# A change to a kernel

A Trainium2 kernel in raw Bass for eight cores. Each change is traced through the code before it is run; then its result is given, and at the end why.

## The inputs

The reference program's inputs, by name, type and shape, before any split over the cores:

~~~text
x: float32 [8, 64, 512]
ctx_1024: float32 [8, 1024, 256]
L0_xattn_Wq: float32 [512, 2048]
L0_xattn_Wk: float32 [256, 2048]
L0_xattn_Wv: float32 [256, 2048]
L0_xattn_Wo: float32 [2048, 512]
L0_xattn_gq: float32 [128]
L0_xattn_gk: float32 [128]
L0_attn_W_in: float32 [512, 512]
L0_attn_W_gate: float32 [2048, 512]
L0_attn_b_gate: float32 [2048]
L0_attn_rms_w: float32 [128]
L0_attn_W_out: float32 [512, 512]
L0_ffn_attn_norm_w: float32 [512]
L0_ffn_q_w: float32 [2048, 512]
L0_ffn_k_w: float32 [512, 512]
L0_ffn_v_w: float32 [512, 512]
L0_ffn_o_w: float32 [512, 2048]
L0_ffn_q_norm_w: float32 [128]
L0_ffn_k_norm_w: float32 [128]
L0_ffn_ffn_norm_w: float32 [512]
L0_ffn_gate_w: float32 [8, 512]
L0_ffn_wg: float32 [8, 352, 512]
L0_ffn_wu: float32 [8, 352, 512]
L0_ffn_wd: float32 [8, 512, 352]
L1_xattn_Wq: float32 [512, 512]
L1_xattn_bq: float32 [512]
L1_xattn_Wk: float32 [256, 512]
L1_xattn_bk: float32 [512]
L1_xattn_Wv: float32 [256, 512]
L1_xattn_bv: float32 [512]
L1_xattn_Wkv_dca: float32 [256, 1024]
L1_xattn_bkv_dca: float32 [1024]
L1_xattn_qn_w: float32 [32]
L1_xattn_qn_b: float32 [32]
L1_xattn_kn_w: float32 [32]
L1_xattn_kn_b: float32 [32]
L1_xattn_kn_dca_w: float32 [32]
L1_xattn_kn_dca_b: float32 [32]
L1_xattn_Wo: float32 [512, 512]
L1_xattn_bo: float32 [512]
L1_attn_wq: float32 [512, 512]
L1_attn_bq: float32 [512]
L1_attn_wk: float32 [512, 512]
L1_attn_bk: float32 [512]
L1_attn_wv: float32 [512, 512]
L1_attn_bv: float32 [512]
L1_attn_wo: float32 [512, 512]
L1_attn_bo: float32 [512]
L1_ffn_ln_w: float32 [512]
L1_ffn_ln_b: float32 [512]
L1_ffn_W1: float32 [2048, 512]
L1_ffn_b1: float32 [2048]
L1_ffn_W2: float32 [512, 2048]
L1_ffn_b2: float32 [512]
~~~

## The kernel

This version passes the check below. Parts that the changes do not touch are left out, as marked.

~~~python
from contextlib import ExitStack
import concourse.bass as bass
import numpy as np
from concourse import mybir
F32 = mybir.dt.float32
F32R = mybir.dt.float32r
BF16 = mybir.dt.bfloat16
I32 = mybir.dt.int32
ALU = mybir.AluOpType
ACT = mybir.ActivationFunctionType
AX = mybir.AxisListType
CORES = 8
P = 128
T, D = 64, 512
FC = D // P
KEYS, C = 1024, 256
KT, CC = KEYS // P, C // P
H = 16
# ... lines 19 to 27 left out
NH = 4
# ... lines 29 to 35 stand in the diff
MXB = 32
ROUNDER = 1.5 * 2.0 ** 23
# ... lines 38 to 44 stand in the diff
    def __init__(self, sem):
# ... lines 46 to 50 left out
class Kit:
    def __init__(self, nc, dram):
        self.nc, self.dram = nc, dram
        self.buf, self.loaded = {}, {}
# ... lines 55 to 65 left out
    def ps(self, name, shape, ctx, dt=F32):
        return ctx.enter_context(self.nc.psum_tensor("ps_" + name, shape, dt))
    def load(self, sp, name, src=None, dst=None, as_name=None):
        key = as_name or name
        self.loaded[key] = self.nc.alloc_semaphore("loaded_" + key)
        sp.dma_start(self.buf[name][:] if dst is None else dst,
                     self.dram[name] if src is None else src).then_inc(self.loaded[key], 16)
    def arrived(self, eng, *names):
        for name in names:
            self.used.add(name)
            eng.wait_ge(self.loaded[name], 16)
def place(k, ctx, buffers):
    nc = k.nc
    base, top = -(-nc.sbuf_base // 64) * 64, nc.sbuf_top
    ctx.enter_context(nc.sbuf_tensor("sb_all", [P, (top - base) // 4 - 16], F32))
# ... lines 81 to 84 left out
        for name, _, _, first, last in sorted(buffers, key=order):
# ... lines 86 to 98 left out
        k.buf[name] = nc.alloc_sbuf_tensor_at("sb_" + name, list(shape), dt, offset=at_of[name])
def memory():
    return [
# ... lines 102 to 125 left out
        ("att0_zmax", [P, 2, 512], F32, B_ATT0, B_ATT0),
# ... lines 127 to 133 stand in the diff
        ("cell_rows", [P, 2, 512], F32, B_CELL, B_CELL),
        ("l0a_xp_rows", [P, DH], F32, B_CELL, B_CELL),
        ("l0a_xp", [P, FC, T], F32, B_CELL, B_CELL),
        ("l0a_gates", [P, 4, NH, T], F32, B_CELL, B_CELL),
# ... lines 138 to 145 stand in the diff
        ("l0f_hidden", [T, D], F32, B_CAUSAL, B_CAUSAL),
        ("l0f_qk", [P, H + G, T], F32, B_CAUSAL, B_CAUSAL),
# ... lines 148 to 158 left out
        ("l0f_route_small", [P, 4], F32, B_EXPERTS, B_EXPERTS),
        ("l0f_before", [P, E, E], F32, B_CAUSAL, B_EXPERTS),
# ... lines 161 to 169 stand in the diff
        ("l1f_w2T", [P, 4 * FC, D], BF16, B_EXPERTS, B_MX),
        ("l1f_ident", [P, P], BF16, B_EXPERTS, B_MX),
# ... lines 172 to 237 left out
def shared_rooms(k):
# ... lines 239 to 250 left out
    spaces = [b[f"wqk_room{i}"][:] for i in range(2)]
    b["l0f_wqk"] = [spaces[f // 2][:, (f % 2) * 2560:(f % 2 + 1) * 2560] for f in range(FC)]
    for i, space in enumerate(spaces):
# ... lines 254 to 264 stand in the diff
    b["l1x_bq"] = spaces[0][:, 4096:4096 + DH]
    b["l1x_ctx_rep"] = spaces[0][:, 4352:4608].rearrange("p (c h n) -> p c h n", c=CC, h=8)
    b["l0x_wkT"] = b["l0x_fold_room"][:].rearrange("p (h n) -> p h n", h=H)
    b["l0a_w_in"], b["l0a_w_out"] = [b["l0x_fold_room"][:, i * 2048:(i + 1) * 2048].rearrange("p (f n) -> p f n", f=FC) for i in range(2)]
def wait(eng, sem, value):
    if value > 0:
        eng.wait_ge(sem, value)
def rsqrt(k, dve, y, v, t):
    nv, link = k.nc.vector, k.dve.link
# ... lines 274 to 289 left out
    nv, link = k.nc.vector, k.dve.link
# ... lines 291 to 304 left out
    nv, link = k.nc.vector, k.dve.link
# ... lines 306 to 317 left out
def products(pe, out, pairs):
    for n, (lhsT, rhs) in enumerate(pairs):
        last = pe.matmul(out, lhsT, rhs, start=(n == 0), stop=(n == len(pairs) - 1))
    return last
def split_pairs(a, b):
    return [(a[0], b[0]), (a[0], b[1]), (a[1], b[0])]
def keep_warm(k, pe, bank, n):
    ident = k.buf["ident"][:]
    for _ in range(n):
        pe.matmul(bank[:, 0:2 * P], ident, ident.unsqueeze(1).to_broadcast([P, 2, P]), start=True, stop=True)
def tokens_to_features(k, pe, out, xn):
    for f in range(FC):
        last = pe.transpose(out[:, f * T:(f + 1) * T], xn[:, f * P:(f + 1) * P], k.buf["ident"][0:T, 0:T])
# ... lines 331 to 333 left out
        for half in range(2):
# ... lines 335 to 341 left out
    for half in range(2):
        last = nv.tensor_tensor(x[:, half * DH:(half + 1) * DH], x[:, half * DH:(half + 1) * DH], bank[half * T:(half + 1) * T, 0:DH], ALU.add)
# ... lines 344 to 346 left out
        last = pe.transpose(out[:, i * P:(i + 1) * P], rows[:, i * P:(i + 1) * P], k.buf["ident"][:])
# ... lines 348 to 352 left out
def attend0_block(k):
    nc, b = k.nc, k.buf
    with ExitStack() as ctx:
        ps = k.ps("att0", [P, 8, 512], ctx)
        ps_x, ps_q, ps_qT = ps[:, 4, :], ps[:, 4:6, :], ps[:, 6:8, :]
# ... lines 358 to 360 left out
        S = lambda what: k.sem("att0_" + what)
# ... lines 362 to 367 left out
        scores_done, scaled, maxed, top_turned, top_ready, top_read, spread = (
            S("scores_done"), S("scaled"), S("maxed"), S("top_turned"), S("top_ready"), S("top_read"), S("spread"))
# ... lines 370 to 372 left out
        z, zmax, top, rk = b["att0_z"], b["att0_zmax"], b["att0_top"], b["rk0"]
# ... lines 374 to 379 left out
        def slot(half, t):
            return ps[:, 4 + t % 4, :] if half == 0 else ps[:, t % 2, :]
# ... lines 382 to 388 left out
                def load(*names):
                    for name in names:
                        k.load(sp, name, dst=b[name])
# ... lines 392 to 456 left out
                def spread_max(half):
                    pe.wait_ge(top_ready, half + 1)
                    for i in range(4):
                        last = pe.matmul(ps_max[half][:, i * P:(i + 1) * P], top[:, half, i:i + 1].to_broadcast([P, P]), b["ident"][:], start=True, stop=True)
                    last.then_inc(spread, 1)
# ... lines 462 to 575 left out
                    nv.tensor_tensor(tl[:, q], b["ctxT"][:, q], th[:, q].bitcast(F32), ALU.subtract).then_inc(ctx_split, 1)
# ... lines 577 to 600 left out
                def lower(half, t):
                    if t == 0:
                        dve.wait_ge(spread, half + 1)
                    nv.tensor_tensor(z[:, half, t, :], z[:, half, t, :], ps_max[half], ALU.subtract).then_inc(lowered, 1)
# ... lines 605 to 656 left out
def cell_block(k):
    nc, b = k.nc, k.buf
    with ExitStack() as ctx:
# ... lines 660 to 662 left out
        ps_x = k.ps("l0a_xT", [P, 512], ctx)
        ps_ms = k.ps("l0a_ms", [P, 512], ctx)
        ps_warm = k.ps("cell_warm", [P, 512], ctx)
        S = lambda what: k.sem("cell_" + what)
        values_done, values_stored, values_turned, heads_ready, out_done = (
# ... lines 668 to 674 left out
        with nc.Block() as block:
            @block.sync
            def _(sp):
                for name in ("l1x_wk", "l1x_bk", "l0f_aux", "l0f_gate_w"):
                    k.load(sp, name)
                for i in range(2):
# ... lines 681 to 691 stand in the diff
            @block.tensor
            def _(pe):
                k.arrived(pe, "l0x_wv")
                for n in range(2):
# ... lines 696 to 702 left out
                    last.then_inc(values_done, 1)
                for n in range(2):
                    pe.wait_ge(values_stored, n + 1)
# ... lines 706 to 811 left out
def load_expert(k, sp, e):
    slot = e % SLOTS
    k.load(sp, "l0f_up", k.dram["l0f_up"][e], k.buf[f"l0f_up{slot}"][:], f"up{e}")
    k.load(sp, "l0f_down", k.dram["l0f_down"][e], k.buf[f"l0f_down{slot}"][:], f"down{e}")
def load_part(k, sp, i):
    k.load(sp, "l1f_part", k.dram["l1f_w"][i], k.buf[f"l1f_part{i % PART_SLOTS}"][:], f"part{i}")
def exponents(k, dve, i):
    nv, link = k.nc.vector, k.dve.link
# ... lines 820 to 824 left out
    link(dve, nv.tensor_scalar(top[:].bitcast(I32), top[:].bitcast(I32), 0x7F800000, None, ALU.bitwise_and))
# ... lines 826 to 831 stand in the diff
# ... lines 832 to 838 left out
def round_part(k, act, steps, i):
# ... lines 840 to 842 left out
    k.nc.scalar.activation(raw, raw, ACT.Identity, bias=rounders[:, 0:1]).then_inc(steps.shifted, 1)
    act.wait_ge(steps.shifted, i + 1)
    k.nc.scalar.activation(raw, raw, ACT.Relu, bias=rounders[:, 1:2], scale=-1.0).then_inc(steps.rounded, 1)
def causal_block(k, steps):
# ... lines 847 to 849 left out
    with ExitStack() as ctx:
        ps_q = k.ps("l0f_qk", [P, 3, 512], ctx)
        ps_v = k.ps("l0f_v", [P, 512], ctx)
        ps_r = k.ps("l0f_swapped", [P, 3, 512], ctx)
        ps_x = k.ps("l0f_x", [P, 512], ctx)
        S = lambda what: k.sem("l0f_" + what)
        const_ready, zeroed = S("const_ready"), S("const_zeroed")
        xn_ready, xT_done, xT_ready = S("xn_ready"), S("xT_done"), S("xT_ready")
        qk_done, stored, squared, qk_turned, scaled, v_done, v_ready, rooted = (
# ... lines 859 to 863 left out
# ... lines 864 to 869 stand in the diff
# ... lines 870 to 878 left out
# ... lines 879 to 893 stand in the diff
                swap, mask, before = b["l0f_swap"], b["l0f_mask"], b["l0f_before"]
# ... lines 895 to 898 left out
                ng.memset(before[:], 1.0).then_inc(zeroed, 1)
# ... lines 900 to 917 left out
                for i in range(2):
# ... lines 919 to 932 stand in the diff
                pe.wait_ge(dca_read, 1)
                for n, (first, last) in enumerate(parts):
# ... lines 935 to 937 left out
                for n, (first, last) in enumerate(parts):
                    pe.wait_ge(scaled, n + 1)
                    pe.wait_ge(squared, n + 1)
# ... lines 941 to 947 stand in the diff
# ... lines 948 to 950 left out
# ... lines 951 to 968 stand in the diff
                                     probT[:, 2 * g:2 * g + 2, :].rearrange("p a n -> p (a n)"), start=True, stop=True)
# ... lines 970 to 982 stand in the diff
                    for r in range(first, last):
                        done = activation(squares[:, r], ps_q[:, n, (r - first) * P:(r - first + 1) * P], ACT.Square, accum_out=root[:, 0, r:r + 1])
                    done.then_inc(squared, 1)
                act.wait_ge(v_done, 1)
# ... lines 987 to 1006 stand in the diff
# ... lines 1007 to 1013 left out
                nv.tensor_tensor(b["xT"][:], flat(ps_x), over(w_norm[0], T), ALU.mult).then_inc(xT_ready, 1)
# ... lines 1015 to 1017 left out
                link(dve, nv.tensor_tensor(key[:], ps_r[0:DCA, 2, :], b["l1x_bk_dca"][:], ALU.add))
# ... lines 1019 to 1061 left out
    nv, link = k.nc.vector, k.dve.link
    p, n = x.shape[0], x.shape[1]
    top, inverse = small[0:p, 0, 0:n], small[0:p, 1, 0:n]
    over = lambda v: v.unsqueeze(2).to_broadcast([p, n, MXB])
    link(dve, nv.tensor_reduce(top, x, AX.X, ALU.max, apply_absolute_value=True))
# ... lines 1067 to 1075 left out
def experts_block(k, steps):
    nc, b = k.nc, k.buf
    with ExitStack() as ctx:
        ps_u = k.ps("l0f_up", [P, 2, 512], ctx)
        ps_i = k.ps("l0f_innerT", [P, 512], ctx).rearrange("p (a n) -> p a n", a=2)
        ps_t = k.ps("l1f_scales", [P, 512], ctx)
        ps_d = k.ps("l0f_down", [P, 512], ctx)
        ps_w = k.ps("l1f_wT", [P, 4, 4, P], ctx, BF16)
        ps_l = k.ps("l0f_logits", [P, 512], ctx)
        S = lambda what: k.sem("moe_" + what)
        up_done, tanh_done, gated, inner_ready, inner_turned, innerT_ready, down_done = (
            S("up_done"), S("tanh_done"), S("gated"), S("inner_ready"), S("inner_turned"), S("innerT_ready"), S("down_done"))
# ... lines 1088 to 1094 stand in the diff
        ident16, w1T, w2T = b["l1f_ident"], b["l1f_w1T"], b["l1f_w2T"]
# ... lines 1096 to 1099 left out
        over = lambda v: v.unsqueeze(2).to_broadcast([P, PART // MXB, MXB])
        with nc.Block() as block:
            @block.sync
            def _(sp):
# ... lines 1104 to 1121 stand in the diff
                for i in range(2, PARTS):
# ... lines 1123 to 1127 left out
            def _(pe):
                def up(e):
                    k.arrived(pe, f"up{e}")
                    wait(pe, inner_ready, e - 1)
                    packed(pe, ps_u[:, e % 2, 0:I], b["l0f_h2T"], up_cols(e), FC, (0, I), I).then_inc(up_done, 1)
                def turn_inner(e):
                    pe.wait_ge(inner_ready, e + 1)
                    wait(pe, innerT_ready, e)
# ... lines 1136 to 1138 left out
                def down(e):
# ... lines 1140 to 1145 left out
                    last.then_inc(down_done, 1)
                def turn_part(i):
                    pe.wait_ge(part_done, i + 1)
                    wait(pe, stored, i)
                    for r in range(4):
                        for c in range(4):
                            dst = ps_w[:, c, r, :] if i < 4 else ps_w[:, r, c, :]
                            last = pe.transpose(dst, quant[i % 2][:, (4 * r + c) * P:(4 * r + c + 1) * P], ident16[:])
# ... lines 1154 to 1160 stand in the diff
                k.arrived(pe, "l0f_gate_w")
# ... lines 1162 to 1165 left out
                for e in range(E):
# ... lines 1167 to 1169 left out
                    if e + 2 < E:
                        up(e + 2)
# ... lines 1172 to 1181 stand in the diff
                def store_part(i):
                    act.wait_ge(turned, i + 1)
                    if i < 4:
                        dst, src = w1T[:, :, i * D:(i + 1) * D], ps_w[:].rearrange("p c r n -> p c (r n)")
                    else:
                        dst, src = w2T[:, :, (i - 4) * P:(i - 3) * P], ps_w[:].rearrange("p r c n -> p (r c) n")
                    activation(dst, src, ACT.Identity).then_inc(stored, 1)
                activation(ident16[:], b["ident"][:], ACT.Identity).then_inc(ident_copied, 1)
                def square_keys(t):
                    act.wait_ge(keys_stored, t + 1)
                    wait(act, keys_summed, t)
# ... lines 1193 to 1200 left out
                for e in range(E):
# ... lines 1202 to 1204 left out
                    wait(act, down_done, e - 1)
                    activation(innerT[:, e % 2], ps_i[0:IR, e % 2, 0:2 * P].rearrange("p (j n) -> p j n", j=2), ACT.Identity).then_inc(innerT_ready, 1)
# ... lines 1207 to 1210 left out
                    if e:
# ... lines 1212 to 1221 stand in the diff
                def finish(i):
                    dve.wait_ge(steps.rounded, i + 1)
                    wait(dve, scale_ready, i - 1)
                    wait(dve, turned, i - 1)
# ... lines 1226 to 1251 left out
                def store_keys(t):
                    dve.wait_ge(keys_done, t + 1)
                    nv.tensor_tensor(b["l1x_keys"][:, t, :], ps_l[:], b["l1x_bk"][:], ALU.add).then_inc(keys_stored, 1)
# ... lines 1255 to 1278 left out
                store_keys(KT - 1)
# ... lines 1280 to 1287 stand in the diff
    ss, rk = k.buf["l1x_ss"], k.buf["l1x_rk"]
# ... lines 1289 to 1295 left out
    nv, link = k.nc.vector, k.dve.link
# ... lines 1297 to 1309 left out
def attend1_block(k):
    nc, b = k.nc, k.buf
    with ExitStack() as ctx:
        ps = k.ps("l1x", [P, 8, 512], ctx)
        ps_q, ps_x, ps_dca, ps_d = ps[:, 2, :], ps[:, 3, :], ps[:, 6, :], ps[:, 7, :]
        ps_a, ps_top = ps[:, 0, :], ps[:, 2, :]
        ps_max = [ps[:, 3, :], ps[:, 4, :]]
# ... lines 1317 to 1327 stand in the diff
        dca_scores, dca_shifted, dca_exp, dca_prob, pT_done, pT_ready, d_done, own_ready = (
            S("dca_scores"), S("dca_shifted"), S("dca_exp"), S("dca_prob"), S("dca_pT_done"), S("dca_pT_ready"), S("d_done"), S("own_ready"))
        scores_done, copied, maxed, top_turned, top_read, top_ready, spread = (
            S("scores_done"), S("copied"), S("maxed"), S("top_turned"), S("top_read"), S("top_ready"), S("spread"))
        lowered, exp_done, values_done, added, sums_done = S("lowered"), S("exp_done"), S("values_done"), S("added"), S("sums_done")
        q, a, tmp, small, apart, prob = b["l1x_q"], b["l1x_a"], b["l1x_tmp"], b["l1x_small"], b["l1x_keys_apart"], b["l1x_prob"]
        keys, keyT, values, rows, z, zmax = b["l1x_keys"], b["l1x_keyT"], b["l1x_values"], b["l1x_rows_apart"], b["l1x_z"], b["l1x_zmax"]
# ... lines 1335 to 1342 stand in the diff
        def rows_part(j):
            part = slice(HD1 * j, HD1 * (j + 1))
            return halves_first(rows[part, :, j, :]), turned(ps_a[part])
        def slot(half, i):
            banks = score_banks[half]
            return ps[:, banks[i % len(banks)], :]
        with nc.Block() as block:
# ... lines 1350 to 1354 left out
            def _(pool):
# ... lines 1356 to 1365 left out
                for half, many in enumerate((KT, first_late)):
                    for i in range(1, many):
                        pool.wait_ge(exp_done, half * KT + i + 1)
                        wait(pool, added, half * (KT - 1) + i - 1)
                        first = z[:, half, order[0], :] if i == 1 else total[:, half, :]
# ... lines 1371 to 1380 stand in the diff
                        pe.wait_ge(normed, (t - KT // 2) // 2 + 1)
                    wait(pe, keyT_ready, i - 1)
                    turn(k, pe, ps[:, 4 + i % 2, :], keys[:, t, :], HC).then_inc(keyT_done, 1)
                def scores(half, i):
                    t, n = order[i], half * KT + i
# ... lines 1386 to 1393 stand in the diff
                    last.then_inc(scores_done, 1)
                def turn_max(half):
                    pe.wait_ge(maxed, (half + 1) * (KT - 1))
                    wait(pe, top_read, half)
                    turn(k, pe, ps_top, zmax[:, half, :], 4).then_inc(top_turned, 1)
                def spread_max(half):
                    pe.wait_ge(top_ready, half + 1)
                    for i in range(4):
                        last = pe.matmul(ps_max[half][:, cut(i)], top[:, half, i:i + 1].to_broadcast([P, P]), b["ident"][:], start=True, stop=True)
                    last.then_inc(spread, 1)
                def weigh(half, i):
# ... lines 1405 to 1411 left out
                    if i == KT - 1:
                        last.then_inc(values_done, 1)
# ... lines 1414 to 1420 left out
                tokens_to_features(k, pe, ps_x, b["xn"]).then_inc(xT_done, 1)
# ... lines 1422 to 1452 stand in the diff
                        for side in range(2):
                            last = pe.transpose(ps_dca[:, side * T:(side + 1) * T], prob[:, 8 * side:8 * side + 8, :].rearrange("p h n -> p (h n)"),
                                                b["ident"][0:T, 0:T])
# ... lines 1456 to 1462 stand in the diff
                        last.then_inc(d_done, 1)
# ... lines 1464 to 1468 left out
                for i in range(2, KT):
                    scores(1, i)
# ... lines 1471 to 1483 stand in the diff
                add_up(1, total[:, 1, :], False, True)
# ... lines 1485 to 1493 stand in the diff
                def copy_scores(half, i):
                    act.wait_ge(scores_done, half * KT + i + 1)
                    bias = mask[:, 0:1] if order[i] == 0 else 0.0
                    activation(z[:, half, order[i], :], slot(half, i), ACT.Identity, bias=bias).then_inc(copied, 1)
                def exponentials(half, i):
                    act.wait_ge(lowered, half * KT + i + 1)
# ... lines 1500 to 1509 stand in the diff
                    last = activation(*rows_part(j), ACT.Identity)
# ... lines 1511 to 1523 stand in the diff
                    if i == 5:
                        act.wait_ge(pT_done, 1)
                        activation(b["l1x_dca_pT"][:], ps_dca[:, 0:2 * T].rearrange("p (a n) -> p a n", a=2), ACT.Identity).then_inc(pT_ready, 1)
# ... lines 1527 to 1535 left out
            def _(dve):
# ... lines 1537 to 1540 left out
                def highest(half, i):
# ... lines 1542 to 1548 stand in the diff
                    dve.wait_ge(top_ready, half + 1)
                    dve.sem_inc(top_read, 1)
                def lower(half, i):
                    if i == 0:
                        dve.wait_ge(spread, half + 1)
                    nv.tensor_tensor(z[:, half, order[i], :], z[:, half, order[i], :], ps_max[half], ALU.subtract).then_inc(lowered, 1)
                def join(half):
                    dve.wait_ge(values_done, half + 1)
# ... lines 1557 to 1566 left out
                link(dve, nv.tensor_tensor(q[:], ps_q[:, 0:DH], b["l1x_bq"][:], ALU.add))
# ... lines 1568 to 1579 left out
                nv.tensor_tensor(by_head(b["l1x_dca_values"][:]), by_head(ps_dca), b["l1x_own"][:].unsqueeze(2).to_broadcast([P, H, HD1]),
                                 ALU.mult).then_inc(dv_ready, 1)
# ... lines 1582 to 1593 left out
                        nv.tensor_tensor(prob[:], prob[:], over(small[0:T, 3, :]), ALU.mult).then_inc(dca_prob, 1)
# ... lines 1595 to 1606 stand in the diff
                join(0)
                join(1)
def linear_block(k):
    nc, b = k.nc, k.buf
    VW = P + 4
    with ExitStack() as ctx:
        ps_o = k.ps("lin_o", [P, 512], ctx)
        ps_v = k.ps("lin_v", [P, 512], ctx)
        ps_d = k.ps("lin_d", [P, 512], ctx)
        ps_q = k.ps("lin_q", [P, 512], ctx)
        ps_x = k.ps("lin_x", [P, 512], ctx)
        ps_k = k.ps("lin_k", [P, 512], ctx)
        ps_kv = k.ps("lin_kv", [P, 2, 512], ctx)
        S = lambda what: k.sem("lin_" + what)
        out_done = S("out_done")
        xn_ready, xT_done, xT_ready = S("xn_ready"), S("xT_done"), S("xT_ready")
        k_done, v_done, q_done, k_biased, k_low, k_exp, keys_ready = S("k_done"), S("v_done"), S("q_done"), S("k_biased"), S("k_low"), S("k_exp"), S("keys_ready")
# ... lines 1624 to 1626 left out
        heads, keys, keys_exp, values, kv, rows = b["l1x_heads"], b["l1a_keys"], b["l1a_keys_exp"], b["l1a_values"], b["l1a_kv"], b["l1a_rows"]
# ... lines 1628 to 1727 left out
def mx_block(k):
    nc, b = k.nc, k.buf
    with ExitStack() as ctx:
# ... lines 1731 to 1735 left out
        S = lambda what: k.sem("l1f_" + what)
# ... lines 1737 to 1923 left out
    dram = {name: nc.dram_tensor("in_" + name, a.shape, mybir.dt.from_np(a.dtype), kind="ExternalInput").ap()
            for name, a in {**shared, **own[0]}.items()}
# ... lines 1926 to 1930 left out
~~~

## The check

Each version is built for the chip and then run in the instruction-level simulator with its race detector on. The run must end, and the outputs must be finite and agree with the reference within bounds. A version can fail by a data race, a semaphore race, a deadlock, NaN or inf, wrong values, a read of memory that it has not written, or a refusal by the build. The simulator fills memory that was never written with NaN and refuses most reads of bytes that still belong to an earlier tile.

## Change 1, to the kernel above

~~~diff
--- before.py
+++ after.py
@@ -29,7 +29,7 @@
 E, I = 8, 352
 IH = I // 2
 IC, IR = 4, I // 4
-SLOTS, EARLY = 5, 3
+SLOTS, EARLY = 4, 2
 DH = D // 2
 LOWEST = -3.0e38
 THIRD_ORDER = 3.0 / 8.0
@@ -38,7 +38,6 @@
 PARTS, PART = 8, 4 * D
 PART_SLOTS = 3
 HF = 4 * D // 2
-EARLY_VALUES = 2
 HC = H // 4
 (B_ATT0, B_CELL, B_CAUSAL, B_EXPERTS, B_ATT1, B_LINEAR, B_MX) = range(7)
 class Steps:
@@ -127,7 +126,7 @@
         ("att0_top", [P, 2, 4], F32, B_ATT0, B_ATT0),
         ("l0x_share", [P, PAIRS], F32, B_ATT0, B_CELL),
         ("means0", [P, CC, H, T], F32, B_ATT0, B_CELL),
-        ("ctxT1", [P, CC, KEYS], F32, B_EXPERTS, B_ATT1),
+        ("ctxT1", [P, CC, KEYS], F32, B_CELL, B_EXPERTS),
         ("l0x_heads", [P, H, T], F32, B_CELL, B_CELL),
         ("l0a_b_gate", [P, 4 * NH], F32, B_ATT0, B_CELL),
         ("l0a_rms_w", [P, 1], F32, B_ATT0, B_CELL),
@@ -138,8 +137,12 @@
         ("l0a_cell", [P, NH, T], F32, B_CELL, B_CELL),
         ("l0a_square", [P, NH, T], F32, B_CELL, B_CELL),
         ("l0a_ms", [T, 3, NH], F32, B_CELL, B_CELL),
-        ("wqk_room0", [P, 5120], F32, B_CELL, B_ATT1),
-        ("wqk_room1", [P, 5120], F32, B_CELL, B_ATT1),
+        ("wqk_room0", [P, 5120], F32, B_CELL, B_EXPERTS),
+        ("wqk_room1", [P, 5120], F32, B_CELL, B_EXPERTS),
+        ("l1x_values", [P, KT, D], F32, B_CAUSAL, B_ATT1),
+        ("l1x_wv", [P, CC, D], F32, B_CELL, B_CAUSAL),
+        ("l1x_ss", [P, KT, H], F32, B_EXPERTS, B_ATT1),
+        ("l1x_rk", [P, KT, H], F32, B_EXPERTS, B_ATT1),
         ("l0f_wv_room", [P, 2048], F32, B_CELL, B_EXPERTS),
         ("l0f_aux", [P, 2 * FC + 2 + 2 * T], F32, B_CELL, B_CAUSAL),
         ("l0f_gate_w", [P, FC, E], F32, B_CELL, B_EXPERTS),
@@ -161,9 +164,9 @@
         ("l0f_shares", [P, E], F32, B_EXPERTS, B_EXPERTS),
         ("l0f_inner", [P, 2, IH], F32, B_EXPERTS, B_EXPERTS),
         ("l0f_innerT", [IR, 2, 2, P], F32, B_EXPERTS, B_EXPERTS),
-    ] + [(f"l0f_up{i}", [P, FC, 2 * I], F32, B_CAUSAL if i else B_CELL, B_EXPERTS) for i in range(EARLY)
-    ] + [(f"l1f_part{i}", [P, PART], F32, B_CAUSAL, B_EXPERTS) for i in range(2)
-    ] + [(f"l0f_down{i}", [IR, IC, D], F32, B_CAUSAL if i else B_CELL, B_EXPERTS) for i in range(EARLY)
+    ] + [(f"up_room{i}", [P, FC * 2 * I], F32, B_CAUSAL, B_ATT1) for i in range(EARLY)
+    ] + [(f"l1f_part{i}", [P, PART], F32, B_EXPERTS if i else B_CAUSAL, B_EXPERTS) for i in (0, 2)
+    ] + [(f"l0f_down{i}", [IR, IC, D], F32, B_CAUSAL, B_EXPERTS) for i in range(EARLY)
     ] + [(f"l1f_part_q{i}", [P, PART], BF16, B_EXPERTS, B_EXPERTS) for i in range(2)
     ] + [(f"l1f_{what}{i}", [P, PART // MXB], F32, B_CAUSAL, B_EXPERTS) for i in range(2) for what in ("part_top", "part_inverse")] + [
         ("l1f_w1T", [P, FC, 4 * D], BF16, B_EXPERTS, B_MX),
@@ -254,11 +257,14 @@
         b[f"l0f_up{EARLY + i}"] = space[:, 0:2816].rearrange("p (f n) -> p f n", f=FC)
         b[f"l0f_down{EARLY + i}"] = space[0:IR, 2816:4864].rearrange("p (c n) -> p c n", c=IC)
     b["l0f_wv"] = b["l0f_wv_room"][:].rearrange("p (f n) -> p f n", f=FC)
-    b["l1f_part2"] = b["l0f_wv_room"][:]
-    b["l1x_wq"] = spaces[0][:, 0:2048].rearrange("p (f n) -> p f n", f=FC)
-    b["l1x_wv"], b["l1x_wdv"] = [spaces[0][:, i * 1024:(i + 1) * 1024].rearrange("p (c n) -> p c n", c=CC) for i in (2, 3)]
-    b["l1x_ss"], b["l1x_rk"] = [spaces[0][:, 4864 + i * KT * H:4864 + (i + 1) * KT * H].rearrange("p (t h) -> p t h", h=H) for i in range(2)]
-    b["l1x_values"] = spaces[1][:, 0:KT * D].rearrange("p (t n) -> p t n", n=D)
+    b["l1f_part1"] = b["l0f_wv_room"][:]
+    ups = [b[f"up_room{i}"][:] for i in range(EARLY)]
+    for i, up in enumerate(ups):
+        b[f"l0f_up{i}"] = up.rearrange("p (f n) -> p f n", f=FC)
+    b["l1x_wq"] = ups[0][:, 0:2048].rearrange("p (f n) -> p f n", f=FC)
+    b["l1x_bq"] = ups[0][:, 2048:2048 + DH]
+    b["l1x_ctx_rep"] = ups[0][:, 2304:2560].rearrange("p (c h n) -> p c h n", c=CC, h=8)
+    b["l1x_wdv"] = ups[1][:, 0:1024].rearrange("p (c n) -> p c n", c=CC)
     b["l0f_above"] = spaces[1][:, 4864:4992].rearrange("p (a e n) -> p a e n", a=2, e=E)
     b["l1x_rk_early"] = spaces[1][:, 4992:5120].rearrange("p (t h) -> p t h", h=H)
     b["l1x_rk_late"] = b["l1x_tmp"][:, 0:KT * H].rearrange("p (t h) -> p t h", h=H)
@@ -681,11 +687,13 @@
                     k.load(sp, "l0f_wqk", k.dram["l0f_wqk"][:, 2 * i:2 * i + 2, :],
                            b[f"wqk_room{i}"][:].rearrange("p (f n) -> p f n", f=2), f"l0f_wqk{i}")
                 k.load(sp, "l0f_wv", dst=b["l0f_wv"])
-                for name in ("l1x_ctx_dca", "l1x_wdk", "l1x_bk_dca", "l1x_norm_vecs"):
+                for name in ("l1x_ctx_dca", "l1x_wdk", "l1x_wv"):
+                    k.load(sp, name)
+                k.load(sp, "ctxT1", k.dram["ctxT"])
+                for name in ("l1x_bk_dca", "l1x_norm_vecs"):
                     k.load(sp, name)
                 sp.wait_ge(out_done, 1)
                 k.load(sp, "l0f_wo", dst=b["l0f_wo"])
-                load_expert(k, sp, 0)
             @block.gpsimd
             def _(pool):
                 k.clear_spent()
@@ -826,6 +834,8 @@
     return nv.tensor_scalar(inverse[:].bitcast(I32), top[:].bitcast(I32), -1.0, float(260 << 23), ALU.mult, ALU.add)
 def block_scale(k, i, out):
     return k.nc.vector.tensor_scalar(out, k.buf[f"l1f_part_top{i % 2}"][:], -2.0 ** -6, None, ALU.mult)
+def value_rows(k, pe, out, t):
+    return products(pe, out, [(k.buf["ctxT1"][:, c, t * P:(t + 1) * P], k.buf["l1x_wv"][:, c, :]) for c in range(CC)])
 class PartSteps:
     def __init__(self, k):
         self.rounders_ready, self.exps_ready, self.scaled, self.shifted, self.rounded = (
@@ -864,6 +874,8 @@
         dca_done, dca_read, dca_ready, dca_turned, apart_zeroed = (
             S("dca_done"), S("dca_read"), S("dca_ready"), S("dca_turned"), S("apart_zeroed"))
         dca_split = S("dca_split")
+        values_done, values_stored = S("l1x_values_done"), S("l1x_values_stored")
+        value_banks = [ps_v[:], ps_q[:, 2, :], ps_v[:], ps_v[:], ps_v[:], ps_q[:, 0, :], ps_q[:, 0, :], ps_q[:, 1, :]]
         key, apart = b["l1x_key"], b["l1x_keys_apart"]
         kd_w, kd_b = [b["l1x_norm_vecs"][0:DCA, i, :].unsqueeze(1).to_broadcast([DCA, H, HD1]) for i in (3, 4)]
         aux, root, prob, small = b["l0f_aux"], b["l0f_root"], b["l0f_prob"], b["l0f_small"]
@@ -879,15 +891,15 @@
         with nc.Block() as block:
             @block.sync
             def _(sp):
-                for e in range(1, EARLY):
+                load_part(k, sp, 0)
+                for e in range(EARLY):
                     load_expert(k, sp, e)
-                for i in range(2):
-                    load_part(k, sp, i)
                 sp.wait_ge(qk_done, 3)
-                for e in range(EARLY, SLOTS):
+                load_expert(k, sp, EARLY)
+                sp.wait_ge(v_done, 1)
+                load_part(k, sp, 1)
+                for e in range(EARLY + 1, SLOTS):
                     load_expert(k, sp, e)
-                sp.wait_ge(v_done, 1)
-                load_part(k, sp, 2)
             @block.gpsimd
             def _(pool):
                 ng = nc.gpsimd
@@ -919,14 +931,20 @@
                     scale_part(k, pool, steps, i)
             @block.tensor
             def _(pe):
+                def values(t):
+                    value_rows(k, pe, value_banks[t], t).then_inc(values_done, 1)
                 k.arrived(pe, "l1x_wdk", "l1x_ctx_dca")
                 products(pe, ps_r[0:DCA, 2, :], [(b["l1x_ctx_dca"][:, c, :], b["l1x_wdk"][:, c, :]) for c in range(CC)]).then_inc(dca_done, 1)
-                keep_warm(k, pe, ps_v, 6)
+                k.arrived(pe, "l1x_wv", "ctxT1")
+                values(0)
+                values(1)
                 pe.wait_ge(xn_ready, 1)
                 tokens_to_features(k, pe, ps_x, b["xn"]).then_inc(xT_done, 1)
                 k.arrived(pe, "l0f_wqk0", "l0f_wqk1", "l0f_wv")
                 pe.wait_ge(xT_ready, 1)
                 for n, (first, last) in enumerate(parts):
+                    if n == 2:
+                        pe.wait_ge(values_stored, 2)
                     packed(pe, ps_q[:, n, 0:(last - first) * P], b["xT"], b["l0f_wqk"], FC, (first * P, (R + first) * P), (last - first) * P
                            ).then_inc(qk_done, 1)
                 output_rows(pe, ps_v, b["xT"], b["l0f_wv"], FC).then_inc(v_done, 1)
@@ -941,7 +959,7 @@
                     pe.matmul(ps_q[:, n, 0:(last - first) * P], b["l0f_swap"][:], qk[:, 2 * first:2 * last, :].rearrange("p a n -> p (a n)"),
                               start=True, stop=True).then_inc(swapped, 1)
                 pe.wait_ge(v_ready, 1)
-                keep_warm(k, pe, ps_v, 3)
+                values(2)
                 pe.wait_ge(rooted, 1)
                 for n in range(G // 2):
                     last = pe.matmul(ps_x[:, n * P:(n + 1) * P], root[:, 1, PAIRS + n:PAIRS + n + 1].to_broadcast([P, P]), b["ident"][:],
@@ -951,18 +969,22 @@
                 for hc in range(HC):
                     last = pe.transpose(ps_r[:, 2, 256 + hc * DCA:256 + (hc + 1) * DCA], key[:, hc * P:(hc + 1) * P], b["ident"][0:DCA, 0:DCA])
                 last.then_inc(dca_turned, 1)
-                keep_warm(k, pe, ps_v, 5)
+                pe.wait_ge(values_stored, 3)
+                values(3)
                 pe.wait_ge(keys_ready, 1)
                 for r in range(PAIRS):
                     last = pe.matmul(ps_r[:, 0, r * T:(r + 1) * T], qk_cos[:, 2 * r:2 * r + 2, :].rearrange("p a n -> p (a n)"),
                                      b["l0f_keyT"][:, r * G // PAIRS, :], start=True, stop=True)
                 last.then_inc(scores_done, 1)
-                keep_warm(k, pe, ps_v, 10)
+                pe.wait_ge(values_stored, 4)
+                values(4)
+                values(5)
+                keep_warm(k, pe, ps_q[:, 1, :], 1)
                 pe.wait_ge(prob_done, 1)
                 for r in range(PAIRS):
                     last = pe.transpose(ps_r[0:T, 1 + r // 4, (r % 4) * P:(r % 4 + 1) * P], prob[:, r, :], b["ident"][:])
                 last.then_inc(probT_done, 1)
-                keep_warm(k, pe, ps_v, 2)
+                keep_warm(k, pe, ps_x, 2)
                 pe.wait_ge(probT_ready, 1)
                 for g in range(G):
                     last = pe.matmul(ps_q[:, 1 + g // 2, (g % 2) * 256:(g % 2 + 1) * 256], b["l0f_v"][:, g * HD0:(g + 1) * HD0],
@@ -970,13 +992,21 @@
                 last.then_inc(heads_done, 1)
                 k.arrived(pe, "l0f_wo")
                 pe.wait_ge(heads_ready, 1)
+                pe.wait_ge(values_stored, 6)
                 output_rows(pe, ps_v, attended, b["l0f_wo"], H).then_inc(out_done, 1)
-                keep_warm(k, pe, ps_q[:, 0, :], 9)
+                values(6)
+                values(7)
+                keep_warm(k, pe, ps_q[:, 2, :], 1)
                 pe.wait_ge(xn_ready, 2)
                 tokens_to_features(k, pe, ps_x, b["xn"]).then_inc(xT_done, 1)
             @block.scalar
             def _(act):
                 activation = nc.scalar.activation
+                def store_values(t):
+                    act.wait_ge(values_done, t + 1)
+                    activation(b["l1x_values"][:, t, :], value_banks[t], ACT.Identity).then_inc(values_stored, 1)
+                store_values(0)
+                store_values(1)
                 for n, (first, last) in enumerate(parts):
                     act.wait_ge(qk_done, n + 1)
                     activation(rows[:, n, 0:(last - first) * P], ps_q[:, n, 0:(last - first) * P], ACT.Identity).then_inc(stored, 1)
@@ -987,20 +1017,26 @@
                 for half in range(2):
                     last = activation(b["l0f_v"][:, half * DH:(half + 1) * DH], ps_v[half * T:(half + 1) * T, 0:DH], ACT.Identity)
                 last.then_inc(v_ready, 1)
+                store_values(2)
                 act.wait_ge(apart_zeroed, 1)
                 act.wait_ge(dca_turned, 1)
                 for j in range(4):
                     part = slice(HD1 * j, HD1 * (j + 1))
                     last = activation(apart[part, :, j, :], ps_r[part, 2, 256:256 + HC * DCA].rearrange("p (c n) -> p c n", c=HC), ACT.Identity)
                 last.then_inc(dca_split, 1)
+                store_values(3)
                 act.wait_ge(shifted, 1)
                 activation(prob[:], prob[:], ACT.Exp).then_inc(exp_done, 1)
+                store_values(4)
+                store_values(5)
                 act.wait_ge(probT_done, 1)
                 activation(probT, ps_r[0:T, 1:3, :].rearrange("p a (r m) -> p (a r) m", m=P), ACT.Identity).then_inc(probT_ready, 1)
                 act.wait_ge(heads_done, 1)
                 activation(attended, ps_q[:, 1:3, :].rearrange("p a (h n) -> p (a h) n", n=T), ACT.Identity).then_inc(heads_ready, 1)
                 for i in range(2):
                     round_part(k, act, steps, i)
+                store_values(6)
+                store_values(7)
             @block.vector
             def _(dve):
                 nv, link = nc.vector, k.dve.link
@@ -1088,7 +1124,6 @@
         ident_copied, part_done, turned, stored = S("ident_copied"), S("part_done"), S("part_turned"), S("part_stored")
         logits_done, route_shifted, route_exp = S("logits_done"), S("route_shifted"), S("route_exp")
         scale_ready = S("part_scale_ready")
-        early_v_done, early_v_stored = S("l1x_early_v_done"), S("l1x_early_v_stored")
         keys_done, keys_stored, keys_squared, keys_summed, rk_ready, keys_normed = (
             S("l1x_" + what) for what in ("keys_done", "keys_stored", "keys_squared", "keys_summed", "rk_ready", "keys_normed"))
         inner, innerT = b["l0f_inner"], b["l0f_innerT"]
@@ -1104,18 +1139,19 @@
                 def part(i):
                     wait(sp, part_done, i - PART_SLOTS + 1)
                     load_part(k, sp, i)
-                k.load(sp, "ctxT1", k.dram["ctxT"])
+                load_part(k, sp, 2)
                 for e in range(SLOTS, E):
                     part(e - SLOTS + PART_SLOTS)
                     sp.wait_ge(down_done, e - SLOTS + 1)
                     load_expert(k, sp, e)
-                part(PARTS - 2)
                 part(PARTS - 1)
                 for name in ("l1x_own", "l1x_v_biases"):
                     k.load(sp, name)
-                sp.wait_ge(down_done, EARLY + 1)
-                for name in ("l1x_ctx_rep", "l1x_wdv", "l1x_wv", "l1x_wq", "l1x_bq"):
+                sp.wait_ge(down_done, SLOTS + 1)
+                for name in ("l1x_wq", "l1x_bq", "l1x_ctx_rep"):
                     k.load(sp, name, dst=b[name])
+                sp.wait_ge(down_done, SLOTS + 2)
+                k.load(sp, "l1x_wdv", dst=b["l1x_wdv"])
             @block.gpsimd
             def _(pool):
                 k.clear_spent()
@@ -1154,7 +1190,6 @@
                     last.then_inc(turned, 1)
                 def keys(t):
                     if t == 0:
-                        k.arrived(pe, "ctxT1")
                         pe.wait_ge(route_shifted, 1)
                     wait(pe, keys_stored, t)
                     products(pe, ps_l[:], [(b["ctxT1"][:, c, t * P:(t + 1) * P], b["l1x_wk"][:, c, :]) for c in range(CC)]).then_inc(keys_done, 1)
@@ -1172,10 +1207,8 @@
                     down(e)
                     keys(e)
                 turn_part(PARTS - 1)
-                k.arrived(pe, "l1x_wv")
                 pe.wait_ge(inner_ready, E)
-                for t in range(EARLY_VALUES):
-                    value_rows(k, pe, ps_u[:, t, :], t).then_inc(early_v_done, 1)
+                keep_warm(k, pe, ps_u[:, 0, :], 8)
             @block.scalar
             def _(act):
                 activation = nc.scalar.activation
@@ -1212,10 +1245,6 @@
                         square_keys(e - 1)
                 square_keys(KT - 1)
                 store_part(PARTS - 1)
-                act.wait_ge(down_done, SLOTS)
-                for t in range(EARLY_VALUES):
-                    act.wait_ge(early_v_done, t + 1)
-                    activation(b["l1x_values"][:, t, :], ps_u[:, t, :], ACT.Identity).then_inc(early_v_stored, 1)
             @block.vector
             def _(dve):
                 nv, link = nc.vector, k.dve.link
@@ -1280,8 +1309,6 @@
                 dve.wait_ge(down_done, E)
                 link(dve, add_rows(nv, b["x"], ps_d))
                 link(dve, layer_norm(k, dve, b["x"][:], b["xn"][:]))
-def value_rows(k, pe, out, t):
-    return products(pe, out, [(k.buf["ctxT1"][:, c, t * P:(t + 1) * P], k.buf["l1x_wv"][:, c, :]) for c in range(CC)])
 def sum_squares(k, t):
     return k.nc.vector.tensor_reduce(k.buf["l1x_ss"][:, t, :], k.buf["l1x_squares"][:].rearrange("p (h d) -> p h d", d=HD1), AX.X, ALU.add)
 def key_scales(k, dve, tiles, scratch):
@@ -1317,11 +1344,10 @@
         out_banks = [ps[:, 6:8, :], ps[:, 0:2, :]]
         sum_cols = [ps[:, 6:8, T:2 * T], ps[:, 2:4, 0:T]]
         score_banks = [[0, 1], [0, 1, 5]]
-        value_banks = [0, 1, 7, 7, 7, 7]
         mask = b["l1x_mask"]
         S = lambda what: k.sem("l1x_" + what)
         zeroed, xT_done, xT_ready = S("zeroed"), S("xT_done"), S("xT_ready")
-        dv_done, dv_ready, v_done, v_stored = S("dv_done"), S("dv_ready"), S("v_done"), S("v_stored")
+        dv_done, dv_ready = S("dv_done"), S("dv_ready")
         rk_ready, normed, keyT_done, keyT_ready = S("late_rk_ready"), S("normed"), S("keyT_done"), S("keyT_ready")
         q_done, q_ready, a_ready, qT_done, qT_ready, aT_done, rows_ready = (
             S("q_done"), S("q_ready"), S("a_ready"), S("qT_done"), S("qT_ready"), S("aT_done"), S("rows_ready"))
@@ -1335,8 +1361,9 @@
         top, total, share = b["l1x_top"], b["l1x_zmax"], b["l1x_share"]
         own, heads = b["l1x_own_heads"], b["l1x_heads"]
         qn_w, qn_b, kn_w = [b["l1x_norm_vecs"][:, i, :].unsqueeze(1).to_broadcast([P, PAIRS, HD1]) for i in range(3)]
-        order = list(range(1, KT)) + [0]
-        first_late = KT // 2
+        order = [1, 2, 3, 0] + list(range(KT // 2, KT))
+        first_late = 2
+        ahead = 4
         cut = lambda t: slice(t * P, (t + 1) * P)
         in_heads = lambda v: v.rearrange("p (c j n) -> p c j n", c=2, j=4)
         turned = lambda bank: bank[:, 0:DH].rearrange("p (j a t) -> p j a t", j=2, a=2)
@@ -1371,10 +1398,6 @@
                         ng.tensor_tensor(total[:, half, :], first, z[:, half, order[i], :], ALU.add).then_inc(added, 1)
             @block.tensor
             def _(pe):
-                def values_of(n):
-                    if n > 2:
-                        pe.wait_ge(v_stored, n)
-                    value_rows(k, pe, ps[:, value_banks[n], :], EARLY_VALUES + n).then_inc(v_done, 1)
                 def turn_keys(i):
                     t = order[i]
                     if t >= KT // 2:
@@ -1386,8 +1409,10 @@
                     if half == 0:
                         pe.wait_ge(keyT_ready, i + 1)
                         wait(pe, copied, i - 1)
+                        wait(pe, maxed, i - 2)
                     else:
                         wait(pe, copied, KT - 1 + i if i < 2 else KT + i - 2)
+                        wait(pe, maxed, KT - 2 + i if i < 2 else KT + i - 4)
                     for c in range(2):
                         last = pe.matmul(slot(half, i)[:, c * 256:(c + 1) * 256], keyT[:, 2 * half + c, cut(t)],
                                          rows[:, 2 * half + c].rearrange("p j n -> p (j n)"), start=True, stop=True)
@@ -1422,31 +1447,25 @@
                 k.arrived(pe, "l1x_wq")
                 pe.wait_ge(xT_ready, 1)
                 output_rows(pe, ps_q, b["xT"], b["l1x_wq"], FC).then_inc(q_done, 1)
-                for n in range(2):
-                    values_of(n)
-                turn_keys(0)
-                turn_keys(1)
+                for i in range(ahead):
+                    turn_keys(i)
                 k.arrived(pe, "l1x_ctx_rep", "l1x_wdv")
                 products(pe, ps_dca, [(b["l1x_ctx_rep"][:, c].rearrange("p h n -> p (h n)"), b["l1x_wdv"][:, c, :]) for c in range(CC)]).then_inc(dv_done, 1)
-                pe.wait_ge(v_stored, 1)
+                keep_warm(k, pe, ps_d, 2)
                 pe.wait_ge(a_ready, 1)
                 turn(k, pe, ps_a, a, 2).then_inc(aT_done, 1)
                 turn(k, pe, ps_x, q, 2).then_inc(qT_done, 1)
-                values_of(2)
                 pe.wait_ge(rows_ready, 2)
-                pe.wait_ge(v_stored, 2)
                 for i in range(KT):
                     scores(0, i)
-                    if i + 2 < KT:
-                        turn_keys(i + 2)
+                    if i + ahead < KT:
+                        turn_keys(i + ahead)
                     if i == 0:
                         pe.wait_ge(qT_ready, 1)
                         for hc in range(HC):
                             last = pe.matmul(ps_q[0:T, hc * 4 * DCA:(hc + 1) * 4 * DCA], b["l1x_qT"][:, hc, :], apart[:, hc].rearrange("p a n -> p (a n)"),
                                              start=True, stop=True)
                         last.then_inc(dca_scores, 1)
-                    if i < 3:
-                        values_of(3 + i)
                     if i == 4:
                         pe.wait_ge(dv_ready, 1)
                         pe.wait_ge(dca_prob, 1)
@@ -1456,7 +1475,6 @@
                         last.then_inc(pT_done, 1)
                     if i == 6:
                         pe.wait_ge(pT_ready, 1)
-                        pe.wait_ge(v_stored, KT - EARLY_VALUES)
                         for hc in range(HC):
                             last = pe.matmul(ps_d[:, hc * T:(hc + 1) * T], b["l1x_dca_values"][:, hc * P:(hc + 1) * P], b["l1x_dca_pT"][:, hc // 2, :],
                                              start=True, stop=True)
@@ -1471,13 +1489,13 @@
                     weigh(0, i - 2)
                 turn_max(1)
                 weigh(0, KT - 2)
+                spread_max(1)
                 weigh(0, KT - 1)
-                spread_max(1)
                 for i in range(KT):
                     weigh(1, i)
                     if i >= first_late:
                         add_up(1, z[:, 1, order[i], :], i == first_late, False)
-                    if i == 5:
+                    if i == 2:
                         pe.wait_ge(added, KT - 1)
                         add_up(0, total[:, 0, :], True, True)
                 pe.wait_ge(added, KT - 1 + first_late - 1)
@@ -1485,9 +1503,6 @@
             @block.scalar
             def _(act):
                 activation = nc.scalar.activation
-                def store_values(n):
-                    act.wait_ge(v_done, n + 1)
-                    activation(values[:, EARLY_VALUES + n, :], ps[:, value_banks[n], :], ACT.Identity).then_inc(v_stored, 1)
                 def store_keys(i):
                     act.wait_ge(keyT_done, i + 1)
                     activation(keyT[:, :, cut(order[i])], ps[:, 4 + i % 2, :].rearrange("p (c n) -> p c n", c=HC), ACT.Identity).then_inc(keyT_ready, 1)
@@ -1500,10 +1515,8 @@
                     activation(z[:, half, order[i], :], z[:, half, order[i], :], ACT.Exp, scale=HD1 ** -0.5).then_inc(exp_done, 1)
                 act.wait_ge(xT_done, 1)
                 activation(b["xT"][:], flat(ps_x), ACT.Identity).then_inc(xT_ready, 1)
-                for n in range(2):
-                    store_values(n)
-                store_keys(0)
-                store_keys(1)
+                for i in range(ahead):
+                    store_keys(i)
                 act.wait_ge(zeroed, 3)
                 act.wait_ge(aT_done, 1)
                 for j in range(2):
@@ -1511,13 +1524,10 @@
                 last.then_inc(rows_ready, 1)
                 act.wait_ge(qT_done, 1)
                 activation(halves_first(b["l1x_qT"][:]), turned(ps_x), ACT.Identity).then_inc(qT_ready, 1)
-                store_values(2)
                 for i in range(KT):
                     copy_scores(0, i)
-                    if i + 2 < KT:
-                        store_keys(i + 2)
-                    if i < 3:
-                        store_values(3 + i)
+                    if i + ahead < KT:
+                        store_keys(i + ahead)
                     if i == 2:
                         act.wait_ge(dca_shifted, 1)
                         activation(prob[:], prob[:], ACT.Exp, scale=HD1 ** -0.5).then_inc(dca_exp, 1)
@@ -1542,7 +1552,8 @@
                     dve.wait_ge(copied, half * KT + i + 1)
                     wait(dve, maxed, half * (KT - 1) + i - 1)
                     before = z[:, half, order[0], :] if i == 1 else zmax[:, half, :]
-                    nv.tensor_tensor(zmax[:, half, :], z[:, half, order[i], :], before, ALU.max).then_inc(maxed, 1)
+                    fresh = slot(half, i) if order[i] else z[:, half, 0, :]
+                    nv.tensor_tensor(zmax[:, half, :], fresh, before, ALU.max).then_inc(maxed, 1)
                 def read_top(half):
                     dve.wait_ge(top_turned, half + 1)
                     nv.tensor_reduce(top[:, half, :], ps_top.rearrange("p (i n) -> p i n", i=4), AX.X, ALU.max).then_inc(top_ready, 1)
@@ -1595,12 +1606,12 @@
                 dve.wait_ge(d_done, 1)
                 nv.tensor_tensor(own[:], flat(ps_d), biases[:, 0, :].unsqueeze(2).to_broadcast([P, FC, T]), ALU.add).then_inc(own_ready, 1)
                 read_top(0)
-                highest(1, 1)
-                for i in range(2, KT):
-                    lower(0, i - 2)
+                lower(0, 0)
+                lower(0, 1)
+                for i in range(1, KT):
                     highest(1, i)
-                lower(0, KT - 2)
-                lower(0, KT - 1)
+                    if i + 1 < KT:
+                        lower(0, i + 1)
                 read_top(1)
                 for i in range(KT):
                     lower(1, i)
~~~

### Trace

1. Hunks in order.
 - Constants: `SLOTS, EARLY = 4, 2`; `EARLY_VALUES` removed.
 - `memory()`: `ctxT1` lives B_CELL to B_EXPERTS; `wqk_room0/1` now end at B_EXPERTS; `l1x_values`, `l1x_wv`, `l1x_ss`, `l1x_rk` become own buffers; `up_room0/1` live B_CAUSAL to B_ATT1; parts 0 and 2 are allocated.
 - `shared_rooms`: part 1 takes the wv room; `l1x_wq`, `l1x_bq`, `l1x_ctx_rep` are put in `ups[0]`, `l1x_wdv` in `ups[1]`.
 - `cell_block`: loads `l1x_wv` and `ctxT1`, no longer expert 0.
 - `causal_block`: computes all eight value tiles between other PE work, with semaphores `values_done` and `values_stored`.
 - `experts_block`: new load order and new `down_done` waits; early values removed.
 - `attend1_block`: new `order`, `ahead = 4`, maxima read from PSUM, added `maxed` waits.

2. Part slots. `load_part` uses slot `i % 3`: part 0 in `l1f_part0`, part 1 in the wv room, part 2 in `l1f_part2`. Part 1 is issued after `sp.wait_ge(v_done, 1)`, so the reads of `l0f_wv` are finished. In experts, e=4..7 gives `part(3)` to `part(6)`, waiting for part_done 1, 2, 3, 4; then `part(7)` waits for 5. Parts 3 to 7 are each loaded once, into a slot whose previous part is done.

3. Expert slots. Experts 0 and 1 go to the up rooms. Expert 2 goes to `spaces[0]` (columns 0:2816, and 2816:4864 on partitions 0:88), expert 3 to `spaces[1]`; both are issued after `qk_done` 3, when all of `l0f_wqk` has been read. In experts, e=4 waits down_done 1, e=5 waits 2, e=6 waits 3, e=7 waits 4. Expert 6 therefore refills slot 2, that is `spaces[0]`, and expert 7 refills slot 3.

4. Value banks in causal: can an unread bank be overwritten? Tile 0 goes to `ps_v`, tile 1 to `ps_q[:, 2, :]`. At n=2 PE waits `values_stored` 2 before it writes that bank, and `output_rows` into `ps_v` follows that wait. Tile 2 writes `ps_v` after `v_ready`; tile 3 after stored 3; tile 4 after stored 4. Tile 5 goes to `ps_q[:, 0, :]`, behind `keys_ready`; the DVE readers of that bank are left out. `output_rows` for wo waits stored 6. Tiles 6 and 7 use banks 0 and 1: tile 5 is stored, and `heads_ready` closes bank 1.

5. Can ACT and PE block each other there? ACT stores 0 and 1 first, before the qk copies, and PE issues tiles 0 and 1 before the qk products. Store 2 stands after `v_ready`, store 3 after `dca_split`; PE asks for stored 3 only after issuing the `dca_turned` transposes that ACT needs in between. Stores 4 and 5 stand before the probT copy, and PE issues tiles 4 and 5 before the probT transposes. No cycle shows on printed lines.

6. Attend1: is a score bank overwritten before DVE has read it? In half 0 `scores(0, i)` reuses the bank of i-2, and `highest(0, i-2)` brings maxed to i-2, which is the wait. In half 1, i=0 needs maxed 6 and i=1 needs 7: the added `KT - 2 + i`. From i=3 the bank of i-3 needs 7+(i-3)=i+4, equal to `KT + i - 4`. DVE waits `copied` before reading the bank, so ACT and DVE do not meet in it. Each maximum takes one PSUM input, the other being in SBUF.

7. The late loads of experts. `sp.wait_ge(down_done, SLOTS + 1)` is 5, so down(4) is finished, and with it expert 4, the last user of `up_room0`. For `l1x_wq`, at `ups[0][:, 0:2048]`, the target is free. `down_done` 6 covers expert 5 in `up_room1`, so `l1x_wdv` is free too. The question is whether `l1x_bq` and `l1x_ctx_rep` really lie in `ups[0]`.

8. The hunk covers old lines 254 to 264: three context lines, five removed, three context lines ending in `b["l1x_rk_late"] = ...`. Old lines 265 and 266, printed in the kernel right after that place, are
 `b["l1x_bq"] = spaces[0][:, 4096:4096 + DH]` and
 `b["l1x_ctx_rep"] = spaces[0][:, 4352:4608]...`.
 The diff does not remove them. The headers agree: this hunk leaves an offset of +6 (3 before it, 14-11 within it), and the next one is 681 to 687, also +6. So both old lines run after the new assignments and rebind the two names. The final addresses are columns 4096:4608 of `wqk_room0`.

9. What lies there when the loads run? The view `l0f_down2` is columns 2816:4864 on partitions 0:88. Expert 6 was loaded into it after down_done 3. `l1x_bq` writes 4096:4352 on the 128 partitions, which is columns 256:512 of chunk c=2 of that view; `l1x_ctx_rep` writes 4352:4608, the first half of chunk c=3. The only wait before them is down_done 5. down(6), which reads all the chunks of `l0f_down2`, gives the seventh increment. So these DMA writes and the PE reads of down(6) touch the same bytes and nothing orders them. Before the change slot 3 held only expert 3, and the wait of 4 covered it.

10. Does another wait order them? The load sequence after down_done 5 has `l1x_wq`, then these two; the wait for 6 comes after them, and 6 would still be too small. PE waits for the arrival of expert 6's data, not for `l1x_bq`, before down(6). The write of `l0f_down2` by expert 6's own DMA also overlaps these writes; the Trainium skill (DMA: Bandwidth & Descriptors) states that two DMAs through one queue are not ordered in completion, and needs a wait on the first's semaphore, which SP does not make.

11. A second effect: `wqk_room0` now ends at B_EXPERTS, so `place` may give these bytes to a buffer of B_ATT1, while `q` is formed with `b["l1x_bq"]` there. The placement is left out, and this comes later anyway.

12. Weighing. The changes in causal and in the score loop close on printed waits. The surviving aliases put `l1x_bq` and `l1x_ctx_rep` onto expert 6's down weights without an order; this holds on every schedule and is met in the experts block. Corrupted expert output, or a bias lost in `attend1_block`, would follow later. The race detector is expected to report the unordered accesses first, with wrong values as the less likely label.

Verdict before the run: it fails with a data race (chance of passing: 4 in 100).

### Result

The version failed with a data race.

~~~text
RaceCondition: Single-core race (core 0)
WRITE(sb_wqk_room0_88) without proper synchronization with prior op WRITE(sb_wqk_room0_88) that updates loaded_down6 to 16, but this WRITE only waited on loaded_down6 >= 0 since its last clear or decrement (16 increments before that are not counted). Both are SDMA packets (numbered per (queue, engine) ring, over the whole run, in the order their producers registered them): prior is packets on HWDGE queue of SP (qSPDynamicHW) engines 0,1,2,3,4,5,6,7,8,9,10 (#53 on engine 0); current is packets on HWDGE queue of SP (qSPDynamicHW) engines 0,1,2,3,4,5,6,7,8,9,10,11,12,13,14,15 (#61 on engine 0): t [cut]
Prior Instruction I-2133 :  SP DMACopy out=[dt.float32@sb_wqk_room0_88_set+2816:[[5120, 88], [1, 2048]]] in=[dt.float32@in_l0f_down_set+1081344:[[2048, 88], [1, 2048]]] queue=qSPDynamicHW mode=Copy oob_is_err=True cce_op=AluOpType.bypass single_packet=False ant_dge_precooked=True  update:S[loaded_down6]+=16
Current Instruction I-2145 :  SP DMACopy out=[dt.float32@sb_wqk_room0_88_set+4096:[[5120, 128], [1, 256]]] in=[dt.float32@in_l1x_bq_set:[[256, 128], [1, 256]]] queue=qSPDynamicHW mode=Copy oob_is_err=True cce_op=AluOpType.bypass single_packet=False ant_dge_precooked=True  update:S[loaded_l1x_bq]+=16
~~~

## Trying a fix

Steps 8 and 9 found this fault. I-2133 is expert 6's down load, columns 2816:4864 of `sb_wqk_room0_88`, raising `loaded_down6`; I-2145 loads `in_l1x_bq` at 4096:4352, through the surviving `spaces[0]` line. Both stale aliases, `l1x_ctx_rep` included, must go.

~~~diff
--- before.py
+++ after.py
@@ -269,6 +269,4 @@
     b["l1x_rk_early"] = spaces[1][:, 4992:5120].rearrange("p (t h) -> p t h", h=H)
     b["l1x_rk_late"] = b["l1x_tmp"][:, 0:KT * H].rearrange("p (t h) -> p t h", h=H)
-    b["l1x_bq"] = spaces[0][:, 4096:4096 + DH]
-    b["l1x_ctx_rep"] = spaces[0][:, 4352:4608].rearrange("p (c h n) -> p c h n", c=CC, h=8)
     b["l0x_wkT"] = b["l0x_fold_room"][:].rearrange("p (h n) -> p h n", h=H)
     b["l0a_w_in"], b["l0a_w_out"] = [b["l0x_fold_room"][:, i * 2048:(i + 1) * 2048].rearrange("p (f n) -> p f n", f=FC) for i in range(2)]
~~~

Both names now keep their places in `up_room0`, columns 2048:2304 and 2304:2560, beside `l1x_wq` and within 2816. Expert 4 is that room's last user, and `down_done` 5 closes it; the room lives through B_ATT1. No buffer size or count changes. The remaining risk is a second fault hidden behind this one, in left-out readers of the causal banks or of `l1x_rk_early`; the printed waits close, so passing is likely. Chance of passing: 86 in 100.

The patched version passed the check.

The run confirms that, without the two `spaces[0]` lines, nothing the check can see is left unordered; the patched version was not run on a chip. The patch cures the fault: neither load touches expert 6's bytes. It adds no wait and gives up no part of the change. No hunk was tested alone.

## Why change 1 failed

The deciding rule is in the Trainium skill (DMA: Bandwidth & Descriptors): two DMAs on one queue are not ordered in completion. Their writes are ordered if the second DMA is issued after a wait on the first one's semaphore, made by the issuing engine or by another engine that it waits for in turn.

In the passing kernel the same two lines were safe. With five slots `spaces[0]` held no expert but expert 3, and the wait `EARLY + 1` = 4 covered down(3).

On a chip the outputs could be wrong too (not run): either DMA may land last, and the bias can land before down(6) reads its weights.

The trace in hindsight. Steps 8 to 10 decided it: the hunk offsets show that both aliases survive, and step 10 names the reported pair of writes.

Step 6, "Each maximum takes one PSUM input", is false: where `order[i]` is 0 (i = 3) `fresh` is `z[:, half, 0, :]`, so no input is in PSUM. Step 9, "The only wait before them is down_done 5", is false: SP also waited `down_done` 1 to 4 and `part_done` up to 5, though none of these waits names expert 6's load.

The other slot, wait and column numbers recount correctly. Steps 4 and 5 leaned on left-out DVE lines; the patched version settles them for the check. Step 12's "close on printed waits" therefore says too much for causal, where step 4 itself notes that the DVE readers of one bank are left out. Step 11's doubt depends on the unseen placement; the patched version lacks it, since neither name is left in `wqk_room0`.

To carry over. When a change moves a named view to another room, check that no older assignment of that name still runs after the new one, because the last one wins. When the slot count also changes, recount which late expert reuses the old room.
